# A change to a kernel

A Trainium2 kernel in raw Bass. Each change is traced through the code before it is run; then its result is given, and at the end why.

## The inputs

From the reference program:

~~~python
kernel_name = 'mk_gnn_resnorm_d4_gnn_r16_9a7dcf'
~~~

The reference program's inputs, by name, type and shape:

~~~text
x: float32 [6250, 128]
src: int32 [100000]
dst: int32 [100000]
edge_attr_128: float32 [100000, 128]
edge_weight: float32 [100000]
L0_gnn_W1: float32 [128, 64]
L0_gnn_b1: float32 [64]
L0_gnn_W2: float32 [64, 128]
L0_gnn_b2: float32 [128]
L1_gnn_W: float32 [128, 128]
L1_gnn_b: float32 [128]
L2_gnn_enc_W: float32 [128, 128]
L2_gnn_enc_b: float32 [128]
L2_gnn_W1: float32 [5, 128, 256]
L2_gnn_b1: float32 [5, 256]
L2_gnn_bn1_g: float32 [5, 256]
L2_gnn_bn1_b: float32 [5, 256]
L2_gnn_W2: float32 [5, 256, 128]
L2_gnn_b2: float32 [5, 128]
L2_gnn_bn_g: float32 [5, 128]
L2_gnn_bn_b: float32 [5, 128]
L3_gnn_Wq1: float32 [128, 128]
L3_gnn_bq1: float32 [128]
L3_gnn_Wk1: float32 [128, 128]
L3_gnn_bk1: float32 [128]
L3_gnn_Wv1: float32 [128, 128]
L3_gnn_bv1: float32 [128]
L3_gnn_We1: float32 [1, 128]
L3_gnn_Ws1: float32 [128, 128]
L3_gnn_bs1: float32 [128]
L3_gnn_Wq2: float32 [128, 128]
L3_gnn_bq2: float32 [128]
L3_gnn_Wk2: float32 [128, 128]
L3_gnn_bk2: float32 [128]
L3_gnn_Wv2: float32 [128, 128]
L3_gnn_bv2: float32 [128]
L3_gnn_We2: float32 [1, 128]
L3_gnn_Ws2: float32 [128, 128]
L3_gnn_bs2: float32 [128]
~~~

## The kernel

This version passes the check below. Parts that the changes do not touch are left out, as marked.

~~~python
import concourse.bass as bass
import concourse.mybir as mybir
from contextlib import ExitStack
F32 = mybir.dt.float32
I32 = mybir.dt.int32
BF16 = mybir.dt.bfloat16
I16 = mybir.dt.int16
ALU = mybir.AluOpType
ACT = mybir.ActivationFunctionType
AX = mybir.AxisListType
P = 128
N, E, D, HID = 6250, 100000, 128, 64
LAYERS, HEADS, HEAD = 5, 4, 32
EDGE_TILES = -(-E // P)
NODE_TILES = -(-N // P)
WINDOWS = NODE_TILES + 1
COLS = WINDOWS * P
GROUP = 4
RING = 4
# ... lines 20 to 23 left out
KCOLS = KBLOCKS * P
CHUNK = 400
CHUNKS = COLS // CHUNK
FULL = N // CHUNK
TURN = 5
STEPS = WINDOWS // TURN
SLOTS = 4
# ... lines 31 to 40 left out
        self.sem = ctx.enter_context(nc.semaphore(name))
        self.base = credit
        self.credit = credit
    def at(self, n):
        return self.base + n
    def passed(self, n):
        self.base += n
class Ctx:
    pass
def _setup(ctx, nc):
# ... lines 51 to 57 left out
    c.C = sb("bigC", [P, COLS])
    c.DE = sb("bigDE", [P, 2 * COLS])
    c.D = c.DE[:, 0:COLS]
# ... lines 61 to 63 left out
    c.gbuf, c.ebuf, c.sel = (
# ... lines 65 to 69 left out
    c.idx = sb("idx", [P, RING, GROUP], I32)
    c.srcK = sb("srcK", [P, KCOLS], I32)
    c.relK = sb("relK", [P, KCOLS])
# ... lines 73 to 76 left out
    c.ones = sb("ones", [P, P])
    c.bias = sb("bias", [P, 3, D])
    c.iota = sb("iota", [P, P])
    c.small = sb("small", [P, 64])
    c.eps = sb("eps", [P, 1])
    c.node = sb("node", [P, NODE_TILES])
    c.idx_dense = sb("idx_dense", [P, GROUP], I32)
# ... lines 84 to 94 left out
    def gate(name, credit=CREDIT):
        g = Gate(ctx, nc, name, credit)
        c.gates[name] = g
        return g
    c.index = gate("index")
    c.select = gate("select")
    c.joined = gate("joined")
    c.message = gate("message")
    c.product = gate("product")
    c.added = gate("added")
# ... lines 105 to 111 left out
    c.meaned = gate("meaned")
    c.small_dve = gate("small_dve")
    c.small_pe = gate("small_pe")
    c.small_pool = gate("small_pool")
    c.tick_pe = gate("tick_pe")
    c.tick_act = gate("tick_act")
    c.tick_dve = gate("tick_dve")
    c.tick_pool = gate("tick_pool")
    c.tick_sp = gate("tick_sp")
    c.staged = gate("staged")
    c.cleared = gate("cleared")
    c.applied = gate("applied")
    c.keyed = gate("keyed")
    c.expanded = gate("expanded")
    c.fed = gate("fed")
    c.counted = gate("counted")
    c.told = gate("told")
    c.high = gate("high")
# ... lines 130 to 135 stand in the diff
    c.dense_attr = gate("dense_attr", 0)
    c.dense_row = gate("dense_row", 0)
    c.source = [gate(f"source{i}", 0) for i in range(2)]
    c.row = [gate(f"row{i}", 0) for i in range(2)]
    c.gathered = [gate(f"gathered{i}", 0) for i in range(RING)]
    c.attrs = [gate(f"attrs{i}", 0) for i in range(RING)]
    c.loaded = gate("loaded", 0)
    c.stored = [gate(f"stored{i}", 0) for i in range(SLOTS)]
    c.spilled = [gate(f"spilled{i}", 0) for i in range(RING)]
    c.moved = gate("moved", 0)
    c.whole = gate("whole")
    c.names = [0]
    def name(what):
        c.names[0] += 1
        return f"{what}_{c.names[0]}"
    c.name = name
    return c
def _hold(eng, gate, n, tick=None):
    v = gate.at(n)
    eng.wait_ge(gate.sem, v)
    if tick is not None and not isinstance(v, int):
        eng.sem_inc(tick.sem, 1)
# ... lines 158 to 161 left out
def _start(c, ins):
# ... lines 163 to 169 left out
    for i in (0, 1):
        loads.append((c.We[:, i, :], ins[f"L3_gnn_We{i + 1}"].to_broadcast([P, D])))
    with nc.Block() as block:
# ... lines 173 to 182 left out
        def _(e):
# ... lines 184 to 186 left out
            e.memset(c.ones[:, :], 1.0)
            e.memset(c.eps[:, :], EPS)
    with nc.Block() as block:
        @block.gpsimd
        def _(e):
            _small(c, e, c.small_pool, 1, lambda: e.iota(
                c.idx[:, :, :].rearrange("p a b -> p (a b)"), [[1, RING * GROUP]], base=0, channel_multiplier=0))
# ... lines 194 to 197 left out
            _small(c, e, c.small_pool, 1, lambda: e.iota(c.iota[:, :], [[1, P]], base=0, channel_multiplier=0,
                                                          allow_small_or_imprecise_dtypes=True))
            _small(c, e, c.small_pool, 1, lambda: e.iota(c.node[:, :], [[P, NODE_TILES]], base=0, channel_multiplier=1,
                                                          allow_small_or_imprecise_dtypes=True))
def _walk(c, ins, dram):
    nc = c.nc
    s = c.small
    start, edge_lo, edge_hi, full, steps, ends, shift, number = (
        c.B[:, 64 * i:64 * i + WINDOWS] for i in range(8))
# ... lines 207 to 216 left out
    grid = c.grid = c.C[:, 0:KBLOCKS * NODE_TILES].rearrange("p (k n) -> p k n", n=NODE_TILES)
    grid2 = c.C[:, 512:512 + KBLOCKS * NODE_TILES].rearrange("p (k n) -> p k n", n=NODE_TILES)
    bounds = c.B[:, 832:832 + WINDOWS]
    n = NODE_TILES
    with nc.psum_tensor("walk_ps", [P, WINDOWS], F32) as ps:
# ... lines 222 to 233 left out
        with nc.Block() as block:
            @block.vector
            def _(e):
                _small(c, e, c.small_dve, 1, lambda: e.tensor_copy(flat, raw))
                with e.Fori(0, WINDOWS) as i:
                    _hold(e, c.added, i, c.tick_dve)
                    e.tensor_scalar(hit, flat, bounds[:, bass.ds(i, 1)], 0.0, ALU.is_lt, ALU.add,
                                    accum_out=start[:, bass.ds(i, 1)]).then_inc(c.added.sem, 1)
        c.added.passed(WINDOWS)
        with nc.Block() as block:
            @block.tensor
            def _(e):
                e.matmul(ps[:, :], c.ones[:, :], start, start=True, stop=True).then_inc(c.small_pe.sem, 1)
# ... lines 247 to 312 left out
    with nc.psum_tensor("rel_ps", [P, 1024], F32) as rel_ps, nc.psum_tensor("src_ps", [P, 1024], F32) as src_ps, \
            nc.psum_tensor("w_ps", [P, 1024], F32) as w_ps:
# ... lines 315 to 328 left out
        with nc.Block() as block:
# ... lines 330 to 337 left out
            def _(e):
                for k in range(KBLOCKS):
                    for ps, at in ((rel_ps, c.B[:, 3072:]), (src_ps, c.B[:, 2048:])):
                        e.transpose(ps[:, k * P:k * P + P], at[:, k * P:k * P + P], c.ident[:, :])
                    last = e.transpose(w_ps[:, k * P:k * P + P], rows_w[:, k, :], c.ident[:, :])
                last.then_inc(c.small_pe.sem, 1)
# ... lines 344 to 362 left out
def _degree(c, root, share, dram):
# ... lines 364 to 366 left out
    total, shared = (c.D[0:WINDOWS, i * P:i * P + P] for i in range(2))
    half = c.gbuf[:, :, :, :].rearrange("p a b x -> p (a b x)").bitcast(BF16)
    near, iota, one = half[:, 0:KCOLS], half[:, KCOLS:KCOLS + P], half[:, KCOLS + P:KCOLS + P + 1]
    sel = c.sel[:, :, :, :].rearrange("p a b x -> p (a b x)").bitcast(BF16)[:, 0:RING * GROUP * P].rearrange(
        "p (a b x) -> p a b x", a=RING, b=GROUP)
    with nc.psum_tensor(c.name("count"), [P, RING, 512], F32) as ps:
        with nc.Block() as block:
            @block.tensor
            def _(e):
                with e.Fori(0, ROUNDS) as i:
                    for g in range(RING):
# ... lines 378 to 380 left out
                        for r in range(GROUP):
                            last = e.matmul(ps[:, g, r:r + 1], sel[:, g, r, :], one,
                                            start=True, stop=True)
                        last.then_inc(c.product.sem, 1)
# ... lines 385 to 402 left out
        for gate in (c.product, c.select, c.counted):
            gate.passed(GROUPS)
    with nc.psum_tensor(c.name("by_pair"), [P, 1024], F32) as ps, \
            nc.psum_tensor(c.name("total"), [P, P], F32) as sum_ps:
        with nc.Block() as block:
            @block.tensor
            def _(e):
                for k in range(KBLOCKS):
                    last = e.transpose(ps[:, k * P:k * P + P], count[:, k * P:k * P + P], c.ident[:, :])
                last.then_inc(c.turned.sem, 1)
                e.wait_ge(c.chunked.sem, c.chunked.at(1))
                for k in range(KBLOCKS):
                    last = e.matmul(sum_ps[0:NODE_TILES, :], c.grid[:, k, :], by_pair[:, k * P:k * P + P],
                                    start=k == 0, stop=k == KBLOCKS - 1)
                last.then_inc(c.product.sem, 1)
            @block.scalar
            def _(e):
                e.wait_ge(c.turned.sem, c.turned.at(1))
                e.copy(by_pair, ps[:, 0:KCOLS]).then_inc(c.chunked.sem, 1)
                e.wait_ge(c.product.sem, c.product.at(1))
                e.copy(total[0:NODE_TILES, :], sum_ps[0:NODE_TILES, :]).then_inc(c.counted.sem, 1)
    for gate in (c.turned, c.chunked, c.product, c.counted):
# ... lines 425 to 430 left out
    def spread(e):
# ... lines 432 to 434 left out
        for row, to in ((dram.root, root), (dram.share, share)):
            e.dma_start(to, row.rearrange("(a x) -> a x", a=1).to_broadcast([P, COLS])).then_inc(c.moved.sem, 16)
# ... lines 437 to 439 left out
def _select(c, e, q, g, sel=None, near=None, iota=None):
    e.wait_ge(c.product.sem, c.product.at(q - RING + 1))
    sel = c.sel if sel is None else sel
    near = c.relK if near is None else near
    iota = c.iota if iota is None else iota
    e.tensor_tensor(sel[:, g, :, :],
                    near[:, bass.ds(q * GROUP, GROUP)].unsqueeze(2).to_broadcast([P, GROUP, P]),
                    iota[:, :].unsqueeze(1).to_broadcast([P, GROUP, P]), ALU.is_equal
                    ).then_inc(c.select.sem, 1)
# ... lines 449 to 454 left out
def _pass(c, kind, table, agg, width=D, attr=None, query=None, score=None, spill=None, odd=None, weights=()):
# ... lines 456 to 461 left out
    if kind == "look":
        size = RING * GROUP * 2 * D
        gbuf = c.DE[:, 0:size].rearrange("p (a b x) -> p a b x", a=RING, b=GROUP)
        prod, turn = (c.DE[:, size + i * 2 * GROUP * P:size + (i + 1) * 2 * GROUP * P].rearrange(
# ... lines 466 to 472 left out
    with ExitStack() as ctx:
        part = ctx.enter_context(nc.psum_tensor(
            c.name("part"), [P, banks, GROUP, 2 * P if kind in ("look", "attend") else P], F32))
        if kind == "look":
            turned = ctx.enter_context(nc.psum_tensor(c.name("turned"), [P, 2, GROUP, P], F32))
        block = ctx.enter_context(nc.Block())
        if kind == "edge":
            @block.sync
            def _(e):
                _load(c, e, weights)
                with e.Fori(0, ROUNDS) as i:
                    for g in range(RING):
# ... lines 485 to 487 left out
                        for r in range(GROUP):
                            e.dma_start(c.ebuf[:, g, r, :],
                                        attr[bass.ds(tile[r], 1), :, :].rearrange("a p f -> (a p) f")
                                        ).then_inc(c.attrs[g].sem, 16)
# ... lines 492 to 505 left out
        if kind == "attend":
            @block.sync
            def _(e):
                with e.Fori(0, ROUNDS) as i:
                    for g in range(RING):
                        q = i * RING + g
                        _hold(e, c.scored, q - RING + 1, c.tick_sp)
                        e.dma_start(gbuf[:, g, :, :], spill[bass.ds(q, 1), :, :, :].rearrange(
                            "a p r f -> (a p) r f")).then_inc(c.attrs[g].sem, 16)
# ... lines 515 to 540 left out
        else:
# ... lines 542 to 551 left out
            def _(e):
                def index(q, g, rounds):
                    _hold(e, c.joined if kind == "look" else c.product, q - RING + 1, c.tick_act)
                    if kind == "look":
                        _hold(e, c.spilled[g], 16 * rounds, c.tick_act)
                    e.copy(c.idx[:, g, :], c.srcK[:, bass.ds(q * GROUP, GROUP)]).then_inc(c.index.sem, 1)
                index(0, 0, 0)
                index(1, 1, 0)
                with e.Fori(0, ROUNDS) as i:
                    for g in range(RING):
                        q = i * RING + g
                        index(q + 2, (g + 2) % RING, i + (g + 2) // RING)
                        if kind == "edge":
                            e.wait_ge(c.joined.sem, c.joined.at(q + 1))
                            e.activation(gbuf[:, g, :, :], gbuf[:, g, :, :], ACT.Relu).then_inc(c.message.sem, 1)
# ... lines 567 to 572 left out
        def _(e):
            with e.Fori(0, ROUNDS) as i:
                for g in range(RING):
# ... lines 576 to 578 left out
                    if kind == "look":
                        _hold(e, c.message, q - 1, c.tick_pe)
                        for r in range(GROUP):
                            last = e.transpose(turned[:, b, r, :], c.sel[:, g, r, :], c.ident[:, :])
                        last.then_inc(c.turned.sem, 1)
# ... lines 584 to 586 left out
                        for r in range(GROUP):
                            last = e.matmul(part[:, b, r, 0:D + HEADS], turn[:, b, r, :],
                                            query[:, bass.ds(where[r] * (D + HEADS), D + HEADS)],
                                            start=True, stop=True)
                        last.then_inc(c.product.sem, 1)
# ... lines 592 to 601 left out
                    for r in range(GROUP):
                        if kind == "attend":
                            last = e.matmul(part[:, b, r, 0:cell], c.sel[:, g, r, :], msg[:, g, r, :],
                                            start=True, stop=True)
                        else:
                            last = e.matmul(part[0:width, b, r, :], gbuf[:, g, r, 0:width], c.sel[:, g, r, :],
                                            start=True, stop=True)
                    last.then_inc(c.product.sem, 1)
        @block.vector
        def _(e):
            def prepare(q, g, i):
                scores = None if score is None else score[:, bass.ds(q * GROUP * HEADS, GROUP * HEADS)]
                if kind == "edge":
                    _hold(e, c.gathered[g], 16 * GROUP * (i + 1), c.tick_dve)
                    _hold(e, c.attrs[g], 16 * GROUP * (i + 1), c.tick_dve)
                    e.tensor_tensor(gbuf[:, g, :, :], gbuf[:, g, :, :], c.ebuf[:, g, :, :], ALU.add
                                    ).then_inc(c.joined.sem, 1)
                elif kind == "look":
                    b = g % 2
                    weight = c.wK[:, bass.ds(q * GROUP, GROUP)].unsqueeze(2).to_broadcast([P, GROUP, HEADS])
                    _hold(e, c.product, q + 1, c.tick_dve)
                    e.tensor_tensor(edge[:, b, :].rearrange("p (r h) -> p r h", h=HEADS),
                                    part[:, b, :, D:D + HEADS], weight, ALU.mult).then_inc(c.told.sem, 1)
                    _hold(e, c.gathered[g], 16 * GROUP * (i + 1), c.tick_dve)
                    e.tensor_tensor(prod[:, b, :, :], gbuf[:, g, :, 0:D], part[:, b, :, 0:D], ALU.mult
                                    ).then_inc(c.scored.sem, 1)
                    _hold(e, c.scored, q + 1, c.tick_dve)
                    e.tensor_reduce(bare[:, b, :], prod[:, b, :, :].rearrange("p r (h x) -> p (r h) x", h=HEADS),
                                    AX.X, ALU.add).then_inc(c.keyed.sem, 1)
                    _hold(e, c.told, q + 1, c.tick_dve)
                    _hold(e, c.keyed, q + 1, c.tick_dve)
                    e.tensor_tensor(scores, bare[:, b, :], edge[:, b, :], ALU.add).then_inc(c.joined.sem, 1)
            def add(q, g, where, r):
                into = wins[r % lanes][0:width, bass.ds(where, 1), :].rearrange("p a x -> p (a x)")
                e.wait_ge(c.added.sem, c.added.at(q * GROUP + r + 1 - lanes))
                e.tensor_tensor(into, into, part[0:width, g % banks, r, 0:cell], ALU.add
                                ).then_inc(c.added.sem, 1)
# ... lines 639 to 651 left out
            for g in range(2):
                prepare(g, g, 0)
            def steps(i, last):
                for g in range(RING):
                    q = i * RING + g
                    left = RING - 1 - g if last else RING
                    if left > 2:
                        _select(c, e, q + 3, (g + 3) % RING)
                    if left > 1:
                        prepare(q + 2, (g + 2) % RING, i + (g + 2) // RING)
                    if g % 2 == 0:
                        where = _nodes(nc, c, e, q, 2)
                    _hold(e, c.product, q + 1, c.tick_dve)
                    for r in range(GROUP):
                        add(q, g, where[g % 2 * GROUP + r], r)
            with e.Fori(0, ROUNDS - 1) as i:
                steps(i, False)
            steps(ROUNDS - 1, True)
    c.product.passed(GROUPS)
    c.select.passed(GROUPS + (agg is None))
    if agg is not None:
        c.added.passed(PAIRS)
        c.cleared.passed(lanes)
    if kind != "attend":
        c.index.passed(GROUPS + 2)
        for g in c.gathered:
            g.passed(16 * GROUP * ROUNDS)
    if kind == "edge":
        for g in c.attrs:
# ... lines 681 to 686 left out
    if kind == "attend":
        c.expanded.passed(GROUPS)
        for g in c.attrs:
            g.passed(16 * ROUNDS)
    if kind in ("edge", "look"):
        c.joined.passed(GROUPS)
# ... lines 693 to 696 left out
def _room(c, spare):
# ... lines 698 to 700 left out
    def pieces(s, count):
        half, at = (first, s) if s < 30 else (second, s - 30)
        return half[:, at * 3 * D:(at + count) * 3 * D].rearrange("p (a j f) -> p a j f", j=3, f=D)
# ... lines 704 to 707 left out
    r.sel = spare[:, 5376:5888].rearrange("p (b x) -> p b x", b=GROUP)
    r.msg = spare[:, 5888:6400].rearrange("p (b x) -> p b x", b=GROUP)
    r.attr = c.F[:, 4096:4608].rearrange("p (b x) -> p b x", b=GROUP)
    r.gbuf = c.gbuf
    return r
def _narrow_room(c):
    r = Ctx()
    r.depth = 14
    first = c.E[:, 0:NODE_TILES * 96].bitcast(BF16)
    left = c.E[:, NODE_TILES * 96:COLS]
    flat = c.gbuf.rearrange("p a b x -> p (a b x)")
    ring = c.ebuf.rearrange("p a b x -> p (a b x)")
    def pieces(s, count):
        return first[:, s * 3 * HID:(s + count) * 3 * HID].rearrange("p (a j f) -> p a j f", j=3, f=HID)
    r.pieces = pieces
    r.gbuf = flat[:, 0:RING * GROUP * HID].rearrange("p (a b x) -> p a b x", a=RING, b=GROUP)
    spare = ([ring[:, k * 256:(k + 1) * 256] for k in range(8)]
             + [flat[:, 1024 + k * 256:1280 + k * 256] for k in range(4)]
             + [left[:, k * 256:(k + 1) * 256] for k in range(2)])
    r.hots = [x.bitcast(BF16) for x in spare]
    r.stage = [left[:, 512 + k * TURN * HID:512 + (k + 1) * TURN * HID] for k in range(2)]
    r.msg = left[:, 1152:1408].rearrange("p (b x) -> p b x", b=GROUP)
    r.sources = [c.W1[:, :].bitcast(I16), c.W2[:, :, :].rearrange("p a x -> p (a x)").bitcast(I16)]
    r.sel = c.W3[:, :, :]
    r.attr = None
    return r
# ... lines 734 to 758 stand in the diff
        return i * (body // RING) + ((j + body - skipped) // RING + 1)
    def piece(t):
        return room.pieces(t * TURN, min(TURN, NODE_TILES - t * TURN))
    def staged(t):
        count = min(TURN, NODE_TILES - t * TURN)
        return room.stage[t % 2][:, 0:count * width].rearrange("p (t f) -> p t f", f=width)
    with ExitStack() as ctx:
        part = ctx.enter_context(nc.psum_tensor(c.name("part"), [P, RING, GROUP, P], F32))
        wide = ctx.enter_context(nc.psum_tensor(c.name("wide"), [P, GROUP, 512], F32))
        block = ctx.enter_context(nc.Block())
        @block.sync
        def _(e):
            def load_row(t):
                _hold(e, c.low, t - 1, c.tick_sp)
                count = min(TURN, NODE_TILES - t * TURN)
                e.dma_start(staged(t), rows[t:t + 1, :, 0:count, :].rearrange("a p t f -> (a p) t f")
                            ).then_inc(c.row[t % 2].sem, 16)
            def load_source(q, d, b):
                _hold(e, c.hot, (d - 1) * NODE_TILES, c.tick_sp)
                e.dma_start(room.sources[b], dram.src.rearrange("(q x) -> q x", x=GROUP * P)[bass.ds(q, 1), :]
                            .to_broadcast([P, GROUP * P])).then_inc(c.source[b].sem, 16)
            def load_attr(i, n):
# ... lines 781 to 792 stand in the diff
            _load(c, e, weights)
            for t in range(2):
                load_row(t)
            for n in range(skip, items):
                if edge:
                    load_attr(-1, n)
                if 2 <= n - skip < STEPS:
                    load_row(n - skip)
            with e.Fori(0, rounds) as i:
# ... lines 802 to 808 stand in the diff
                e.wait_ge(c.source[half].sem, c.source[half].at(16 * rounds))
            if weights:
                e.wait_ge(c.loaded.sem, c.loaded.at(0))
        @block.gpsimd
        def _(e):
            def fetch(u, to, idx, gate):
                _hold(e, c.index, u + 1, c.tick_pool)
                for r in range(GROUP):
                    e.indirect_dma_start(to[:, r, 0:width], None, table,
                                         bass.IndirectOffsetOnAxis(ap=idx[:, r:r + 1], axis=0)
                                         ).then_inc(gate.sem, 16)
            for n in range(skip, items):
                half, j = place(n)
                if j is None:
                    fetch(n - skip, room.msg, c.idx_dense, c.dense_row)
                else:
                    fetch(n - skip, gbuf[:, j % RING, :, :], c.idx[:, j % RING, :], c.gathered[j % RING])
            with e.Fori(0, rounds) as i:
                for j in range(body):
                    fetch(i * body + (lead + j), gbuf[:, j % RING, :, :], c.idx[:, j % RING, :], c.gathered[j % RING])
        @block.scalar
# ... lines 830 to 842 stand in the diff
                e.wait_ge(c.joined.sem, c.joined.at(q_of(i, n) + 1))
                e.activation(x, x, ACT.Relu).then_inc(c.message.sem, 1)
            def high(t):
                _hold(e, c.row[t % 2], 16 * (t // 2 + 1), c.tick_act)
                e.copy(piece(t)[:, :, 0, :], staged(t)).then_inc(c.high.sem, 1)
# ... lines 848 to 860 stand in the diff
                if 1 <= t <= STEPS:
# ... lines 862 to 876 stand in the diff
                half, j = place(n)
                q = q_of(i, n)
                _hold(e, c.select, q + 1, c.tick_pe)
                if j is None:
# ... lines 881 to 892 stand in the diff
                    _hold(e, c.gathered[j % RING], uses(i, j) * (16 * GROUP), c.tick_pe)
                elif isinstance(i, int):
                    _hold(e, c.dense_row, 16 * GROUP * (half + early - 1), c.tick_pe)
                else:
                    _hold(e, c.message, i * 2 + (half + 1), c.tick_pe)
                for r in range(GROUP):
                    last = e.matmul(into(r), msg[:, r, 0:width], sel[:, r, :], start=True, stop=True)
# ... lines 900 to 906 stand in the diff
                    last = e.matmul(wide[:, r, 0:3 * width], hot[:, r * P:r * P + P],
                                    room.pieces(s, 1).rearrange("p a j f -> p (a j f)"),
                                    start=s == 0, stop=s == NODE_TILES - 1)
                last.then_inc(c.spent.sem, 1)
            for n in range(skip, items):
                scatter(-1, n)
# ... lines 913 to 936 stand in the diff
                    to, plus, got, has = room.msg, room.attr, c.dense_row, c.dense_attr
                    count = half + early - 1
                else:
                    to, plus, got, has = gbuf[:, j % RING, :, :], c.ebuf[:, j % RING, :, :], c.gathered[j % RING], \
                        c.attrs[j % RING]
                    count = uses(i, j)
                _hold(e, got, count * (16 * GROUP), c.tick_dve)
                _hold(e, has, count * (16 * GROUP), c.tick_dve)
# ... lines 945 to 957 stand in the diff
                else:
                    e.tensor_copy(to, third(2)).then_inc(c.summed.sem, 1)
                _hold(e, c.summed, done * 2 + 1, c.tick_dve)
                e.tensor_tensor(to, to, third(1), ALU.add).then_inc(c.summed.sem, 1)
                _hold(e, c.summed, done * 2 + 2, c.tick_dve)
                e.tensor_tensor(to, to, third(0), ALU.add).then_inc((c.joined if edge else c.message).sem, 1)
            def prepare(i, n):
                if place(n)[1] is None and not (isinstance(i, int) and i * items + n < 0):
                    merge(i, n)
                elif edge:
                    join(i, n)
            def hot(i, half, s):
                if s == 0:
                    _hold(e, c.source[half], (i + 1) * 16, c.tick_dve)
                _hold(e, c.spent, i * (2 * NODE_TILES) + (half * NODE_TILES + s + 1 - depth), c.tick_dve)
                e.tensor_scalar(hots[(half * NODE_TILES + s) % depth], room.sources[half], c.node[:, s:s + 1], None,
                                ALU.is_equal).then_inc(c.hot.sem, 1)
            def first(t):
                _hold(e, c.high, t + 1, c.tick_dve)
                e.tensor_tensor(staged(t), staged(t), piece(t)[:, :, 0, :], ALU.subtract).then_inc(c.rest.sem, 1)
            def second(t):
                _hold(e, c.middle, t + 1, c.tick_dve)
                e.tensor_tensor(piece(t)[:, :, 2, :], staged(t), piece(t)[:, :, 1, :], ALU.subtract
                                ).then_inc(c.low.sem, 1)
            def add(i, n, where, r):
                half, j = place(n)
                q = q_of(i, n)
                got = wide[0:width, r, 512 - P:512] if j is None else part[0:width, j % RING, r, :]
                into = wins[0:width, bass.ds(where, 1), :].rearrange("p a x -> p (a x)")
                e.wait_ge(c.added.sem, c.added.at(q * GROUP + r))
# ... lines 988 to 1012 stand in the diff
                    _hold(e, c.product, q_of(i, n) + 1, c.tick_dve)
                    for r in range(GROUP):
                        add(i, n, where[(n - skip) % 2 * GROUP + r], r)
            steps(-1, range(skip, items))
            if lead == STEPS:
                second(STEPS - 1)
            with e.Fori(0, rounds - 1) as i:
                steps(i, range(items))
            steps(rounds - 1, range(items), True)
    for gate in (c.product, c.select):
# ... lines 1023 to 1029 stand in the diff
        if edge:
            c.attrs[g].passed(16 * GROUP * count)
    c.dense_row.passed(16 * GROUP * early)
    if edge:
        c.dense_attr.passed(16 * GROUP * (early + 2 * rounds))
        c.joined.passed(total)
    c.message.passed(total if edge else 2 * rounds)
    for g in (c.hot, c.spent):
        g.passed(2 * rounds * NODE_TILES)
    c.summed.passed(2 * 2 * rounds)
    for b in range(2):
        c.source[b].passed(16 * rounds)
        c.row[b].passed(16 * (STEPS // 2))
    for g in (c.high, c.rest, c.middle, c.low):
        g.passed(STEPS)
def _chunk(i, size=CHUNK):
    return bass.ds(i * size, size)
def _load(c, e, pairs):
    for dst, src in pairs:
        e.dma_start(dst, src).then_inc(c.loaded.sem, 16)
    c.loaded.passed(16 * len(pairs))
def _dense(c, parts, by="act", prepare=None, feed=None, batch=None, sync=None):
# ... lines 1052 to 1054 left out
    rounds = CHUNKS // banks
    ahead = banks // 2
    tail = []
    if batch:
        gain, offset, scale, shift = batch
# ... lines 1060 to 1063 left out
        tail += [
            ("s", lambda e: e.activation(root, means[:, :, 1], ACT.Sqrt, bias=c.eps[:, :])),
            ("v", lambda e: e.reciprocal(root, root)),
            ("v", lambda e: e.tensor_tensor(scale, root, gain, ALU.mult)),
            ("v", lambda e: e.tensor_tensor(root, means[:, :, 0], scale, ALU.mult)),
            ("v", lambda e: e.tensor_tensor(shift, offset, root, ALU.subtract)),
        ]
    with nc.psum_tensor(c.name("dense"), [P, banks, k, 512], F32) as ps, nc.Block() as block:
        if sync:
            block.sync(sync)
        def loop(steps):
            def run(e):
                with e.Fori(0, rounds - 1) as i:
# ... lines 1077 to 1081 left out
        def take(e, who, n, b, tick):
            _hold(e, c.product, n + 1, tick)
            for o, (_, out, bias, func, rows) in enumerate(parts):
                to, got = out[0:rows, _chunk(n)], ps[0:rows, b, o, 0:CHUNK]
                if who == "dve":
                    e.tensor_scalar(to, got, bias, None, ALU.add).then_inc(c.chunked.sem, 1)
                elif bias is None:
                    e.activation(to, got, func).then_inc(c.chunked.sem, 1)
                else:
                    e.activation(to, got, func, bias=bias).then_inc(c.chunked.sem, 1)
        @block.scalar
        def _(e):
            def ready(n):
                for x, by_, plus in prepare or ():
                    e.activation(x[:, _chunk(n)], x[:, _chunk(n)], ACT.Relu, bias=plus, scale=by_
                                 ).then_inc(c.applied.sem, 1)
            def steps(e, n, b, left):
                if left >= ahead:
                    ready(n + ahead)
                if by == "act":
                    take(e, "act", n, b, c.tick_act)
# ... lines 1103 to 1107 left out
        def _(e):
            with e.Fori(0, rounds) as i:
                for b in range(banks):
# ... lines 1111 to 1116 left out
                    for o, (terms, _, _, _, rows) in enumerate(parts):
                        for j, (w, x) in enumerate(terms):
                            last = e.matmul(ps[0:rows, b, o, 0:CHUNK], w, x[0:w.shape[0], _chunk(n)],
                                            start=j == 0, stop=j == len(terms) - 1)
                    last.then_inc(c.product.sem, 1)
        if feed or batch or by == "dve":
            @block.vector
            def _(e):
# ... lines 1125 to 1128 left out
                def steps(e, n, b, left):
                    if left >= ahead:
                        add(n + ahead)
                    if by == "dve":
                        take(e, "dve", n, b, c.tick_dve)
                    if batch:
                        _hold(e, c.chunked, (n + 1) * k, c.tick_dve)
                        for o, (_, out, _, _, _) in enumerate(parts):
                            real = out[:, n * CHUNK:N] if isinstance(n, int) and n == FULL else out[:, _chunk(n)]
                            e.bn_stats(c.stats[:, o, bass.ds(n * 6, 6)], real).then_inc(c.varied.sem, 1)
# ... lines 1139 to 1167 left out
def _turns(e, step, steps=STEPS):
    rounds = steps // SLOTS
# ... lines 1170 to 1174 left out
def _project(c, x, both, query):
    nc = c.nc
    stage = c.sel[:, 0, :, :]
    steps = WINDOWS
    with nc.psum_tensor(c.name("project"), [P, SLOTS, 512], F32) as ps, nc.Block() as block:
        @block.scalar
        def _(e):
            def step(n, b, i):
                _hold(e, c.product, n + 1 - SLOTS, c.tick_act)
                e.copy(stage[:, b, :], x[:, _chunk(n, P)]).then_inc(c.staged.sem, 1)
            _turns(e, step, steps)
        @block.tensor
        def _(e):
            def step(n, b, i):
                _hold(e, c.staged, n + 1, c.tick_pe)
                _hold(e, c.chunked, 2 * (n + 1 - SLOTS), c.tick_pe)
                e.matmul(ps[:, b, 0:3 * D], stage[:, b, :], c.W3[:, 0:3, :].rearrange("p j d -> p (j d)"),
                         start=True, stop=True).then_inc(c.product.sem, 1)
# ... lines 1193 to 1218 left out
def _store(c, out, gate, of, width=D):
# ... lines 1220 to 1232 left out
def _table(c, x, out, width=D, other=None, op=None, apply=None):
# ... lines 1234 to 1236 left out
    with nc.psum_tensor(c.name("turn"), [P, SLOTS, 1024], F32) as ps, nc.Block() as block:
        @block.vector
        def _(e):
            def step(n, b, i):
# ... lines 1241 to 1243 left out
                if other is None:
                    e.tensor_copy(stage[0:width, at:at + size], here).then_inc(c.staged.sem, 1)
# ... lines 1246 to 1249 left out
                e.tensor_tensor(stage[0:width, at:at + size], here, plus, op).then_inc(c.staged.sem, 1)
# ... lines 1251 to 1253 left out
        def _(e):
            def step(n, b, i):
                _hold(e, c.staged, n + 1, c.tick_pe)
                _hold(e, c.chunked, n + 1 - SLOTS, c.tick_pe)
                for t in range(TURN):
                    at = b % 2 * size + t * P
                    last = e.transpose(ps[:, b, t * width:t * width + width], stage[0:width, at:at + P],
                                       c.ident[0:width, 0:width])
                last.then_inc(c.turned.sem, 1)
# ... lines 1263 to 1287 left out
def _norm(c, x, plus, rows, out=None, back=True):
# ... lines 1289 to 1291 left out
    room = stage[:, 2 * size:]
# ... lines 1293 to 1297 left out
    with nc.psum_tensor(c.name("turn"), [P, SLOTS, 1024], F32) as ps, nc.Block() as block:
        @block.vector
        def _(e):
# ... lines 1301 to 1305 left out
            def merge(n, b):
# ... lines 1307 to 1310 left out
                e.tensor_copy(means[:, bass.ds(n * TURN * 2, TURN * 2)], merged[:, b, :]).then_inc(c.scored.sem, 1)
# ... lines 1312 to 1334 left out
            def scale(n, b, i):
# ... lines 1336 to 1345 left out
        def _(e):
            def copy(n, b, i):
                _hold(e, c.turned, n + 1, c.tick_act)
                e.copy(rows[:, _chunk(n, size)], ps[:, b, 0:size]).then_inc(c.chunked.sem, 1)
            def back_copy(n, b, i):
                _hold(e, c.fed, n + 1, c.tick_act)
                e.copy(x[:, _chunk(n, size)], ps[:, b, 0:size]).then_inc(c.chunked.sem, 1)
            _turns(e, copy)
            e.wait_ge(c.whole.sem, c.whole.at(1))
            e.activation(root, by_node[:, :, 1], ACT.Sqrt, bias=c.eps[:, :]).then_inc(c.rooted.sem, 1)
# ... lines 1356 to 1358 left out
        def _(e):
            def turn(n, b, i):
                _hold(e, c.staged, n + 1, c.tick_pe)
                _hold(e, c.chunked, n + 1 - SLOTS, c.tick_pe)
                for t in range(TURN):
                    at = b % 2 * size + t * P
                    last = e.transpose(ps[:, b, t * P:t * P + P], stage[:, at:at + P], c.ident[:, :])
                last.then_inc(c.turned.sem, 1)
            def back_turn(n, b, i):
                _hold(e, c.applied, (n + 1) * TURN, c.tick_pe)
                _hold(e, c.chunked, STEPS + n + 1 - SLOTS, c.tick_pe)
                for t in range(TURN):
                    at = b * size + t * P
                    last = e.transpose(ps[:, b, t * P:t * P + P], c.normal[:, at:at + P], c.ident[:, :])
                last.then_inc(c.fed.sem, 1)
# ... lines 1374 to 1388 left out
def _settle(c, agg, odd, we, skip):
# ... lines 1390 to 1396 left out
    steps = WINDOWS // TURN
# ... lines 1398 to 1401 left out
    with nc.psum_tensor(c.name("settle"), [P, 2, 1024], F32) as ps, nc.Block() as block:
        @block.vector
        def _(e):
            def mix(n, b):
                here = cells[:, bass.ds(n * TURN, TURN), :]
                to = stage[:, b * size:b * size + size].rearrange("p (t h x) -> p t h x", t=TURN, h=HEADS)
# ... lines 1408 to 1416 left out
                e.tensor_tensor(to, to, part, ALU.add).then_inc(c.staged.sem, 1)
# ... lines 1418 to 1430 left out
        def _(e):
            with e.Fori(0, steps // 2) as i:
                for b in range(2):
# ... lines 1434 to 1436 left out
                    for t in range(TURN):
                        at = b * size + t * P
                        last = e.transpose(ps[:, b, t * P:t * P + P], stage[:, at:at + P], c.ident[:, :])
                    last.then_inc(c.turned.sem, 1)
# ... lines 1441 to 1443 left out
def _softmax(c, score, dram):
# ... lines 1445 to 1467 left out
    def turned(forward):
        with nc.psum_tensor(c.name("soft"), [P, 2, 8 * P], F32) as ps, nc.Block() as block:
            @block.tensor
            def _(e):
                for n, (a, z) in enumerate(turns):
                    e.wait_ge(c.chunked.sem, c.chunked.at(n - 1))
                    for j in range(a, z):
                        at = ps[:, n % 2, (j - a) * P:(j - a + 1) * P]
                        if forward:
                            last = e.transpose(at, run[:, j * P:(j + 1) * P], c.ident[:, :])
                        else:
                            last = e.transpose(at, alpha[:, j * P:(j + 1) * P], c.ident[:, :])
                    last.then_inc(c.turned.sem, 1)
# ... lines 1481 to 1487 left out
            def _(e):
                for n, (a, z) in enumerate(turns):
                    e.wait_ge(c.turned.sem, c.turned.at(n + 1))
                    if forward:
                        e.copy(alpha[:, a * P:z * P], ps[:, n % 2, 0:(z - a) * P]).then_inc(c.chunked.sem, 1)
# ... lines 1493 to 1501 left out
    for back in (False, True):
# ... lines 1503 to 1514 left out
        with nc.psum_tensor(c.name("carry"), [P, 2 * P + 8], F32) as ps:
# ... lines 1516 to 1547 left out
def build(nc, ins, out):
    with ExitStack() as ctx:
# ... lines 1550 to 1561 left out
        A, B, C, D_, E_, F = c.A[:, :], c.B, c.C[:, :], c.D, c.E, c.F[:, :]
# ... lines 1563 to 1569 left out
        room = _narrow_room(c)
# ... lines 1571 to 1582 left out
        room = _room(c, B)
# ... lines 1584 to 1590 left out
        room = _room(c, C)
# ... lines 1592 to 1594 left out
        for layer in range(LAYERS):
            def col(name, n, w=1):
                return column[name][:, n:n + w]
            scale, shift = c.small[:, 20:22], c.small[:, 22:24]
# ... lines 1599 to 1639 left out
def kernel(**inputs):
# ... lines 1641 to 1652 left out
    attr = np.zeros((EDGE_TILES * P, D), np.float32)
# ... lines 1654 to 1663 left out
    columns, at = [], {}
    for name in _COLUMNS:
        v = given[name].reshape(-1)
        width = -(-v.size // P)
        block = np.zeros((width * P,), np.float32)
        block[:v.size] = v
        at[name] = (sum(b.shape[1] for b in columns), width)
# ... lines 1671 to 1680 left out
~~~

## The check

Each version is built for the chip and then run in the instruction-level simulator with its race detector on. The run must end, and the outputs must be finite and agree with the reference within bounds. A version can fail by a data race, a semaphore race, a deadlock, NaN or inf, wrong values, a read of memory that it has not written, or a refusal by the build. The simulator fills memory that was never written with NaN and refuses most reads of bytes that still belong to an earlier tile. The race detector takes semaphore waits and drains, with what follows from them, as order. Queue order serves between TensorE's matmuls and transposes, except in the row-tile case below; on another engine it does not order a compute instruction's write after an earlier compute instruction's read, whatever the distance. It also counts as data races, when nothing orders them, two engines on one PSUM bank and 32-partition quadrant, reads included; two matmuls from different row tiles of one tiling mode into one bank and quadrant; and two Pool instructions in which different Q7 cores both read or both write the same 16 partitions, the cores being counted from each operand's start partition. A wait on an engine's compute instruction covers its earlier compute instructions. Most reads of SBUF or PSUM bytes last written under another tensor's name are refused, padding included.

## Change 1, to the kernel above

~~~diff
--- before.py
+++ after.py
@@ -130,6 +130,7 @@
     c.rest = gate("rest")
     c.middle = gate("middle")
     c.low = gate("low")
+    c.near = gate("near")
     c.hot = gate("hot")
     c.spent = gate("spent")
     c.summed = gate("summed")
@@ -734,25 +735,43 @@
 def _mixed(c, kind, table, agg, width, dram, room, attr=None, weights=()):
     nc = c.nc
     edge = kind == "edge"
-    per, spans, skip, rounds = (10, 8, 12, 9) if width == D else (6, 4, 2, 14)
+    per, skip, rounds = (10, 12, 9) if width == D else (6, 2, 14)
     body = 2 * per
     items = body + 2
     lead = items - skip
     total = lead + rounds * items
-    early = sum(n % (per + 1) == per for n in range(skip, items))
-    skipped = skip - skip // (per + 1)
+    denses = (per + 1, items - 1)
+    early = sum(n in denses for n in range(skip, items))
+    skipped = skip - sum(n < skip for n in denses)
     gbuf, hots, depth = room.gbuf, room.hots, room.depth
     wins = agg.rearrange("p (w x) -> p w x", w=WINDOWS)
-    cuts = [NODE_TILES * k // spans for k in range(spans + 1)]
     rows = table.rearrange("(n t p) f -> n p t f", p=P, t=TURN)
     assert total * GROUP >= EDGE_TILES + NODE_TILES - 1 and (total + 2) * GROUP <= KCOLS
     assert body % RING == 0 and body * NODE_TILES // per % depth == 0 and lead >= STEPS
     def place(n):
         turn, n = divmod(n, items)
-        half, at = divmod(n, per + 1)
-        return (half, None) if at == per else (half, turn * body + half * per + at)
+        if n in denses:
+            return denses.index(n), None
+        return None, turn * body + n - (n > denses[0])
     def order(j):
-        return j + j // per
+        turn, j = divmod(j, body)
+        return turn * items + j + (j > per)
+    def before(n):
+        half, j = place(n)
+        if j is not None:
+            return order(j - RING)
+        return n - (per if half else per + 2)
+    def portion(n):
+        if n < per:
+            return 0, n, per
+        if denses[0] <= n < denses[1] - 1:
+            return 1, n - denses[0], per - 1
+        return None
+    def blocks(n):
+        if portion(n) is None:
+            return []
+        half, k, spans = portion(n)
+        return [(half, s) for s in range(NODE_TILES * k // spans, NODE_TILES * (k + 1) // spans)]
     def q_of(i, n):
         return i * items + (lead + n)
     def uses(i, j):
@@ -781,12 +800,8 @@
                 half, j = place(n)
                 q = q_of(i, n)
                 tile = _words(nc, e, c.tRow, q, EDGE_TILES - 1, "clamped when it was made")
-                if j is None:
-                    to, gate = room.attr, c.dense_attr
-                    _hold(e, c.joined, q - per, c.tick_sp)
-                else:
-                    to, gate = c.ebuf[:, j % RING, :, :], c.attrs[j % RING]
-                    _hold(e, c.joined, q_of(i, order(j - RING)) + 1, c.tick_sp)
+                to, gate = (room.attr, c.dense_attr) if j is None else (c.ebuf[:, j % RING, :, :], c.attrs[j % RING])
+                _hold(e, c.joined, q_of(i, before(n)) + 1, c.tick_sp)
                 for r in range(GROUP):
                     e.dma_start(to[:, r, :], attr[bass.ds(tile[r], 1), :, :].rearrange("a p f -> (a p) f")
                                 ).then_inc(gate.sem, 16)
@@ -802,7 +817,7 @@
                 for n in range(items):
                     if n in (0, 3):
                         half = n // 3
-                        load_source(q_of(i, half * (per + 1) + per), i * 2 + half, half)
+                        load_source(q_of(i, denses[half]), i * 2 + half, half)
                     if edge:
                         load_attr(i, n)
             for half in range(2):
@@ -830,13 +845,19 @@
         def _(e):
             def index(i, n):
                 half, j = place(n)
+                to = c.idx_dense[:, :] if j is None else c.idx[:, j % RING, :]
+                _hold(e, c.product, q_of(i, before(n)) + 1, c.tick_act)
+                e.copy(to, c.srcK[:, bass.ds(q_of(i, n) * GROUP, GROUP)]).then_inc(c.index.sem, 1)
+            def select(i, n):
+                half, j = place(n)
                 q = q_of(i, n)
-                if j is None:
-                    to, free = c.idx_dense[:, :], q - per
-                else:
-                    to, free = c.idx[:, j % RING, :], q_of(i, order(j - RING)) + 1
-                _hold(e, c.product, free, c.tick_act)
-                e.copy(to, c.srcK[:, bass.ds(q * GROUP, GROUP)]).then_inc(c.index.sem, 1)
+                to = room.sel if j is None else c.sel[:, j % RING, :, :]
+                _hold(e, c.product, q_of(i, before(n)) + 1, c.tick_act)
+                for r in range(GROUP):
+                    e.activation(to[:, r, :], c.iota[:, :], ACT.Abs, bias=c.relK[:, bass.ds(q * GROUP + r, 1)],
+                                 scale=-1.0).then_inc(c.near.sem, 1)
+                e.wait_ge(c.near.sem, c.near.at(q * GROUP + GROUP))
+                e.activation(to, to, ACT.Relu, bias=c.ones[:, 0:1], scale=-1.0).then_inc(c.select.sem, 1)
             def relu(i, n):
                 half, j = place(n)
                 x = room.msg if j is None else gbuf[:, j % RING, :, :]
@@ -848,13 +869,11 @@
             def middle(t):
                 _hold(e, c.rest, t + 1, c.tick_act)
                 e.copy(piece(t)[:, :, 1, :], staged(t)).then_inc(c.middle.sem, 1)
-            for n in (skip, skip + 1):
+            for n in range(skip, skip + 3):
                 index(-1, n)
+            for n in range(skip, skip + 3):
+                select(-1, n)
             for n in range(skip, items):
-                if n + 2 < items:
-                    index(-1, n + 2)
-                else:
-                    index(0, n + 2 - items)
                 t = n - skip
                 if t < STEPS:
                     high(t)
@@ -862,15 +881,25 @@
                     middle(t - 1)
                 if edge:
                     relu(-1, n)
+                if n + 3 < items:
+                    index(-1, n + 3)
+                else:
+                    index(0, n + 3 - items)
+                select(-1, n + 3)
             if lead == STEPS:
                 middle(STEPS - 1)
-            with e.Fori(0, rounds) as i:
+            def steps(i, last):
                 for n in range(items):
                     half, j = place(n)
-                    if j is not None:
-                        index(i, order(j + 2))
                     if edge:
                         relu(i, n)
+                    if j is not None and not (last and j + 3 >= body):
+                        index(i, order(j + 3))
+                    if not last or n + 3 < items:
+                        select(i, n + 3)
+            with e.Fori(0, rounds - 1) as i:
+                steps(i, False)
+            steps(rounds - 1, True)
         @block.tensor
         def _(e):
             def scatter(i, n):
@@ -881,12 +910,11 @@
                     def into(r):
                         return wide[0:width, r, 512 - P:512]
                     msg, sel = room.msg, room.sel
-                    _hold(e, c.added, (q - per) * GROUP, c.tick_pe)
                 else:
                     def into(r):
                         return part[0:width, j % RING, r, :]
                     msg, sel = gbuf[:, j % RING, :, :], c.sel[:, j % RING, :, :]
-                    _hold(e, c.added, (q_of(i, order(j - RING)) + 1) * GROUP, c.tick_pe)
+                _hold(e, c.added, (q_of(i, before(n)) + 1) * GROUP, c.tick_pe)
                 if edge:
                     _hold(e, c.message, q + 1, c.tick_pe)
                 elif j is not None:
@@ -900,7 +928,7 @@
                 last.then_inc(c.product.sem, 1)
             def expand(i, half, s):
                 if s == 0:
-                    _hold(e, c.added, (q_of(i, half * (per + 1) + per) - per) * GROUP, c.tick_pe)
+                    _hold(e, c.added, (q_of(i, before(denses[half])) + 1) * GROUP, c.tick_pe)
                 _hold(e, c.hot, i * (2 * NODE_TILES) + (half * NODE_TILES + s + 1), c.tick_pe)
                 hot = hots[(half * NODE_TILES + s) % depth]
                 for r in range(GROUP):
@@ -913,24 +941,11 @@
             e.wait_ge(c.low.sem, c.low.at(STEPS))
             with e.Fori(0, rounds) as i:
                 for n in range(items):
-                    half, j = place(n)
                     scatter(i, n)
-                    if j is not None and j - half * per < spans:
-                        for s in range(cuts[j - half * per], cuts[j - half * per + 1]):
-                            expand(i, half, s)
+                    for half, s in blocks(n):
+                        expand(i, half, s)
         @block.vector
         def _(e):
-            def select(i, n):
-                half, j = place(n)
-                q = q_of(i, n)
-                if j is None:
-                    to, free = room.sel, q - per
-                else:
-                    to, free = c.sel[:, j % RING, :, :], q_of(i, order(j - RING)) + 1
-                e.wait_ge(c.product.sem, c.product.at(free))
-                e.tensor_tensor(to, c.relK[:, bass.ds(q * GROUP, GROUP)].unsqueeze(2).to_broadcast([P, GROUP, P]),
-                                c.iota[:, :].unsqueeze(1).to_broadcast([P, GROUP, P]), ALU.is_equal
-                                ).then_inc(c.select.sem, 1)
             def join(i, n):
                 half, j = place(n)
                 if j is None:
@@ -945,13 +960,13 @@
                 e.tensor_tensor(to, to, plus, ALU.add).then_inc(c.joined.sem, 1)
             def merge(i, n):
                 half, _ = place(n)
-                turn, q = n // items, q_of(i, n)
+                turn = n // items
                 done = i * 2 + (turn * 2 + half)
                 to = room.msg[:, :, 0:width]
                 def third(k):
                     return wide[:, :, k * width:(k + 1) * width]
                 _hold(e, c.spent, (done + 1) * NODE_TILES, c.tick_dve)
-                _hold(e, c.product, q - per, c.tick_dve)
+                _hold(e, c.product, q_of(i, before(n)) + 1, c.tick_dve)
                 if edge:
                     _hold(e, c.dense_attr, (done + (early + 1)) * (16 * GROUP), c.tick_dve)
                     e.tensor_tensor(to, third(2), room.attr, ALU.add).then_inc(c.summed.sem, 1)
@@ -988,25 +1003,21 @@
                 e.tensor_tensor(into, into, got, ALU.add).then_inc(c.added.sem, 1)
             e.memset(agg, 0.0).then_inc(c.cleared.sem, 1)
             e.wait_ge(c.cleared.sem, c.cleared.at(1))
-            for n in range(skip, skip + 3):
-                select(-1, n)
             for n in range(skip, skip + 2):
                 prepare(-1, n)
             def steps(i, numbers, last=False):
                 for n in numbers:
-                    half, j = place(n)
                     if not isinstance(i, int) or i >= 0:
-                        if j is not None and j - half * per < spans:
-                            for s in range(cuts[j - half * per], cuts[j - half * per + 1]):
-                                hot(i, half, s)
+                        for half, s in blocks(n):
+                            hot(i, half, s)
                     else:
                         if n - skip < STEPS:
                             first(n - skip)
                         if 1 <= n - skip <= STEPS:
                             second(n - skip - 1)
-                    if not last or n + 3 < items:
-                        select(i, n + 3)
-                    if not last or n + 2 < items:
+                    if place(n + 1)[1] is None:
+                        prepare(i, n + 1)
+                    if place(n + 2)[1] is not None and not (last and n + 2 >= items):
                         prepare(i, n + 2)
                     if (n - skip) % 2 == 0:
                         where = _nodes(nc, c, e, q_of(i, n), 2)
@@ -1023,7 +1034,8 @@
         gate.passed(total)
     c.added.passed(total * GROUP)
     c.cleared.passed(1)
-    c.index.passed(lead + rounds * body + 2)
+    c.index.passed(lead + rounds * body)
+    c.near.passed(total * GROUP)
     for g in range(RING):
         count = sum(j % RING == g for _, j in map(place, range(skip, items)) if j is not None) + rounds * body // RING
         c.gathered[g].passed(16 * GROUP * count)
~~~

### Trace

1. The diff, hunk by hunk.
 - `_setup`: adds gate `near`.
 - Top of `_mixed`: `denses`, `early`, `skipped`, `place`, `order`, and new `before`, `portion`, `blocks`.
 - sync: `load_attr` waits on `joined` through `before`; `load_source` takes `denses[half]`.
 - scalar: `index` uses `before`; the one-hot `select` moves here as four Abs and one Relu into `c.sel`/`room.sel`; lookahead becomes 3; the last round is unrolled.
 - tensor: `added` waits go through `before`; `expand` runs over `blocks(n)`.
 - vector: `select` removed; `merge` waits through `before`; a dense item is prepared one step ahead, a sparse one two.
 - Tail: `index.passed` loses 2, `near.passed(total * GROUP)`.

2. Index maps. Narrow: per 6, items 14, skip 2, lead 12, denses (7, 13); n=0..6 gives j=0..6, n=8..12 gives j=7..11. `order(7)` is 8 and `order(12)` is 14, inverse to `place`. Wide: per 10, items 22, skip 12, lead 10, denses (11, 21); n=0..10 gives j=0..10, n=12..20 gives 11..19. `skipped` is 12-1=11 wide and 2 narrow; `early` is 1 and 2. `uses(-1, 11)` wide: -5 + 20//4 + 1 = 1; `uses(-1, 15)` = 2. Both agree with the slots.

3. `before`. Narrow dense 7 gives -1 (the 13 of the last turn); 13 gives 7. Wide 11 gives -1, 21 gives 11. So each dense item names the previous user of `room.msg`, `room.sel`, `wide`. A sparse item names j-4, the last user of its slot. Smallest wait: n=2 narrow, j=2, `order(-2)`=-3, q=-5, plus 1 = -4; a dense item in the first turn gives -2. The old `order(j - RING)` also produced -4, so the credit is not stretched.

4. Does `blocks` cover all 49 tiles in order? Half 0: n=0..5, six spans; half 1: n=7..11, five spans (wide n=0..9 and 11..19). Spans run from 49k/spans to 49(k+1)/spans, so every s is met once. `hot` and `expand` share `blocks`, hence one order, and 98 % depth is 0 by the assert.

5. Half 1 now opens at the dense item itself. PE at n=7: `scatter` writes `wide[..., 512-P:512]`, then `expand` s=0 writes columns 0:192 of the same banks with start set. Could that meet the vector engine still adding? `_hold(e, c.added, (q_of(i, before(denses[half])) + 1) * GROUP` with before(13)=7 waits for all four adds of item 7. Could it stall? Vector at step 7 issues hots 49..57, needing spent at most 49+9-14=44, then prepares, waits for product of 7 (PE incremented it before `expand`) and adds. It releases PE. Step 8 needs spent 49+19-14=54, which PE supplies at n=7 once those adds are in.

6. The accumulation group. A matmul with start clears the bank's bits, as the Trainium skill states for PSUM, so a dense scatter inside an open group would spoil it. Half 0 closes at n=5 before scatter 7; half 1 closes at n=11 before scatter 13. No scatter falls inside a group.

7. `merge`. Called at step 6 for 7 and step 12 for 13 (wide 10 and 20). It waits `spent` (done+1)*49: all hots of that half were issued at steps up to 5 or 11, and PE's expansion there does not depend on the merge. `product` of `before(n)` frees `room.msg`. PE next touches `wide` only in the dense scatter, which needs `message`.

8. Order of `joined`. Step 5 skips 7; step 6 prepares 7 then 8; step 7 prepares 9. Step 12 prepares 13, then 14. Initial calls cover skip and skip+1. Increments come in q order, which `relu`'s `joined.at(q + 1)` requires. Last round: dense 13 at step 12, items 14 and 15 refused by `last`. Wide prologue item 21 is prepared at step 20 with i*items+n=-1, hence by `join`.

9. Scalar `select`. Abs(-iota + rel) is |rel - iota|; Relu(1 - that) is 1 at equality and 0 at any other integer, exact in fp32. The rows building `relK` are partly left out; an integer index is implied by `is_equal` against iota. Does the Relu read before the Abs results land? `near.at(q * GROUP + GROUP)` follows exactly 4(q+1) Abs instructions, since selects run in q order: three, then n+3 for each n, ending at items-1. Total 208 in narrow, so `near` totals 832, as `passed` says. In `_mixed` only scalar increments it.

10. Are the new operands legal? Bias `relK[:, bass.ds(..., 1)]` is a [128,1] fp32 pointer; the ScalarE material of the Trainium skill allows a per-partition pointer bias with an immediate scale, and lists abs and relu in every table set. A register-held offset in that bias is new on scalar; vector already uses one for `bounds[:, bass.ds(i, 1)]`, and scalar has one in `srcK`. The skill does not say that it is refused. `c.ones[:, 0:1]` holds 1.0 from `_start`; no printed line overwrites it.

11. Slot reuse by selects. Abs overwrites `c.sel` slot j%4 after product of j-4, so after PE read it; PE waits `select` q+1. `room.sel` waits on the earlier dense item. Scalar's own Relu on that slot precedes `select`, PE and `product`, so its write is ordered too.

12. `index` counts. Prologue: 3 + lead, reaching (0,0),(0,1),(0,2); loop j gives j+3; the last round drops three. Total lead + rounds*body, matching `passed`. Pool's u = i*body + lead + j matches the order, prologue dense items included. `c.idx` slot j-1 is overwritten for j+3 after product of j-1; PE ran that only after its gather (through `joined` and `message` in the edge kind).

13. Deadlock through scalar. At step n scalar does `relu(n)` first, then waits for product of at most item n-1: n+3=14 narrow waits item 9 at n=11; n+3=6 waits item 2 at n=3. PE's scatter n-1 needs messages and selects already issued, and `added` of earlier items. `relu(n)` waits `joined` n, issued by vector at n-2 or n-1 from gathers indexed at n-3, or, for a dense item of the main rounds, by `merge` (step 7) with no gather behind it. In the wide prologue `high`, `first`, `middle`, `second` interleave as before, ahead of `relu`. No cycle appears.

14. Removed vector waits. The old `select` waited on `product`; did another vector write lean on it? `join` writes `gbuf` after `gathered`, behind `index` and thus `product`; `merge` has its own wait; `hot` waits `spent`. `load_attr` waits `joined` of the slot's last user, and dense `room.attr` the previous dense item.

15. Sources. The wait `(d - 1) * NODE_TILES` still names the last reader of that buffer; half 1 is loaded at n=3 and first read at n=7 or 11. SP's intervening attr waits concern items four back, so vector is never stuck behind them.

16. Weighing. Counts, slot reuse and PSUM groups all close. The riskiest new access is the half-1 `expand` into `wide` right after the dense scatter, closed by the `added` wait of step 5; the register-offset bias leaves a small build doubt. The forecast is that the version passes.

Verdict before the run: it passes the check (chance of passing: 81 in 100).

### Result

The version passed the check. It also gave the right result on a Trainium2 chip.

## Why change 1 passed

A near version failed with a data race:

~~~text
RaceCondition: Single-core race (core 0)
READ(bigC) without proper synchronization with prior op WRITE(bigC) which is DVE instruction #7183, but this READ is only synchronized with DVE instructions through #7182.
Prior Instruction I-26374 : DVE TensorTensor wait:S[dense_attr]>=64 out=[dt.float32@bigC_set+5888:[[6400, 128], [1, 512]]] in=[dt.float32@bigC_set+5888:[[6400, 128], [1, 512]], dt.float32@bigF_set+4096:[[6400, 128], [1, 512]]] op=AluOpType.add  update:S[joined]++1
[cut]
~~~

From that version to this one:

~~~diff
--- before.py
+++ after.py
@@ -1016,8 +1016,8 @@
                         if 1 <= n - skip <= STEPS:
                             second(n - skip - 1)
+                    if place(n + 1)[1] is None:
+                        prepare(i, n + 1)
                     if place(n + 2)[1] is not None and not (last and n + 2 >= items):
                         prepare(i, n + 2)
-                    if place(n + 1)[1] is None:
-                        prepare(i, n + 1)
                     if (n - skip) % 2 == 0:
                         where = _nodes(nc, c, e, q_of(i, n), 2)
~~~

`joined` is a bare count. `relu` waits `c.joined.at(q_of(i, n) + 1)`, so the wait covers item n only if joins finish in item order. This change prepares a dense item one step ahead and a sparse item two. At the step before a dense item both calls occur (only the end of the last round has one), and `prepare(i, n + 1)` must come first. The rule comes from the code; the message confirms it.

The near version put `prepare(i, n + 2)` first. In the wide prologue at n=20, item 22 was joined before dense item 21. Item 21 has q=-22+10+21=9, so its Relu waits for ten joins past the base: items 12 to 20 give nine and item 22 gives the tenth.

The blamed write fits: its output bigC+5888, 512 wide, is `room.msg` (`spare[:, 5888:6400]`, with `_room(c, C)`). Its operand bigF+4096 is `room.attr`, and `wait:S[dense_attr]>=64` is `count` 1 times 16*4. That is `join` for item 21. Its `third`-free inputs rule out `merge`.

The reader is cut from the message; likely it is the scalar Relu on `room.msg`. Being synchronised only through #7182 fits item 22's join as #7182 and item 21's as #7183 (likely). The near version on a chip: not run.

The trace in hindsight. Step 8 decided it: "step 6 prepares 7 then 8", with increments "in q order, which `relu`'s `joined.at(q + 1)` requires". It also places the wide prologue's item 21 at step 20, the item in the near version's message.

Recounted, one detail is wrong, without effect on the verdict: step 13 has every gather "indexed at n-3", but in the main rounds an `index(i, order(j + 3))` that reaches past a dense item is made four steps ahead, which is only earlier. Step 16 names the half-1 `expand` as riskiest, whereas the near version broke at the order that step 8 closed.

The result settles step 10's doubt over the register-offset bias. It also bears out step 9's guess, resting on left-out lines, that `relK` holds integers, at least for these inputs.

To carry over. When a change gives two kinds of item different prepare-ahead distances but both increment one counting semaphore that is waited on by item number, list the increments in issue order around each switch and check that they follow item order.
